# A change to a kernel

A Trainium2 kernel in Tile. Each change is traced through the code before it is run; then its result is given, and at the end why.

## The inputs

From the reference program:

~~~python
kernel_name = 'mk_prb_d1_jaxref_r4_ecfbfb'
def setup_inputs(seed: int=0):
    np.random.seed(seed)
    _w = jnp.asarray
    def _L0_attn_setup():
        import jax, jax.numpy as jnp
        import numpy as np
        DIM = 512
        HIDDEN = 704
        EPS = 1e-05
        key = jax.random.key(seed)
        ks = jax.random.split(key, 8)
        B, T = (4, 512)
        x = jax.random.normal(ks[0], (B, T, DIM), dtype=jnp.float32)
        Wk = jax.random.normal(ks[1], (HIDDEN, DIM), dtype=jnp.float32) / np.sqrt(DIM)
        Wr = jax.random.normal(ks[2], (HIDDEN, DIM), dtype=jnp.float32) / np.sqrt(DIM)
        Wv = jax.random.normal(ks[3], (DIM, HIDDEN), dtype=jnp.float32) / np.sqrt(HIDDEN)
        time_mix_k = jnp.ones((DIM,), dtype=jnp.float32)
        time_mix_r = jnp.ones((DIM,), dtype=jnp.float32)
        time_decay = jax.random.uniform(ks[4], (HIDDEN,), dtype=jnp.float32, minval=-0.1, maxval=-0.01)
        ln_gamma = jnp.ones((DIM,), dtype=jnp.float32)
        ln_beta = jnp.zeros((DIM,), dtype=jnp.float32)
        return {'x': x, 'time_mix_k': time_mix_k, 'time_mix_r': time_mix_r, 'Wk': Wk, 'Wr': Wr, 'Wv': Wv, 'time_decay': time_decay, 'ln_gamma': ln_gamma, 'ln_beta': ln_beta}
    _L0_attn_in = _L0_attn_setup()
    def _L0_ffn_setup():
        import jax, jax.numpy as jnp
        import numpy as np
        key = jax.random.key(seed)
        k1, k2, k3, k4, k5 = jax.random.split(key, 5)
        B, L, H, N = (2, 512, 512, 2048)
        x = jax.random.normal(k1, (B, L, H), dtype=jnp.float32)
        W0 = jax.random.normal(k2, (N, H), dtype=jnp.float32) * (1.0 / np.sqrt(H))
        bias0 = jax.random.normal(k3, (N,), dtype=jnp.float32) * 0.02
        W1 = jax.random.normal(k4, (H, N), dtype=jnp.float32) * (1.0 / np.sqrt(N))
        bias1 = jax.random.normal(k5, (H,), dtype=jnp.float32) * 0.02
        return {'x': x, 'W0': W0, 'bias0': bias0, 'W1': W1, 'bias1': bias1}
    _L0_ffn_in = _L0_ffn_setup()
    _d = {'L0_attn_x': _L0_attn_in['x'], 'L0_attn_time_mix_k': _L0_attn_in['time_mix_k'], 'L0_attn_time_mix_r': _L0_attn_in['time_mix_r'], 'L0_attn_Wk': _L0_attn_in['Wk'], 'L0_attn_Wr': _L0_attn_in['Wr'], 'L0_attn_Wv': _L0_attn_in['Wv'], 'L0_attn_time_decay': _L0_attn_in['time_decay'], 'L0_attn_ln_gamma': _L0_attn_in['ln_gamma'], 'L0_attn_ln_beta': _L0_attn_in['ln_beta'], 'L0_ffn_W0': _L0_ffn_in['W0'], 'L0_ffn_bias0': _L0_ffn_in['bias0'], 'L0_ffn_W1': _L0_ffn_in['W1'], 'L0_ffn_bias1': _L0_ffn_in['bias1']}
    _x0 = _d['L0_attn_x']
    _d['L0_attn_x'] = jax.random.normal(jax.random.fold_in(jax.random.key(seed), 1), (4, 1024, 512), dtype=_x0.dtype)
    del _x0
    return _d
~~~

## The kernel

This version passes the check below.

~~~python
from contextlib import ExitStack, nullcontext
import concourse.bass as bass
import concourse.tile as tile
from concourse import mybir
from concourse.masks import make_identity
from concourse._compat import with_exitstack
F16 = mybir.dt.float16
F32 = mybir.dt.float32
F32R = mybir.dt.float32r
AF = mybir.ActivationFunctionType
ALU = mybir.AluOpType
P = 128
EPS = 1e-5
@with_exitstack
def time_mix_and_gelu_ffn(
    ctx: ExitStack,
    tc: tile.TileContext,
    x: bass.AP,
    mix_k: bass.AP,
    mix_r: bass.AP,
    wkT: bass.AP,
    wrT: bass.AP,
    wvT: bass.AP,
    decay: bass.AP,
    gamma: bass.AP,
    beta: bass.AP,
    w0T: bass.AP,
    bias0: bass.AP,
    w1T: bass.AP,
    bias1: bass.AP,
    out: bass.AP,
):
    nc = tc.nc
    B, T, C = x.shape
    HID = wkT.shape[1]
    N = w0T.shape[1]
    TB = 512
    NS = TB // P
    NC = C // P
    NN = N // P
    Q = 32
    NF = HID // P
    H0 = NF * P
    HF = P // 2
    assert HID - H0 == HF
    blocks = [(b, t) for b in range(B) for t in range(0, T, TB)]
    def pool(name, bufs, **kw):
        return ctx.enter_context(tc.tile_pool(name=name, bufs=bufs, **kw))
    wide = pool("wide", 1)
    const = pool("const", 1)
    one = pool("one", 1)
    two = pool("two", 2)
    three = pool("three", 3)
    four = pool("four", 4)
    ps_mm = pool("ps_mm", 4, space=bass.MemoryType.PSUM)
    ps_e = pool("ps_e", 4, space=bass.MemoryType.PSUM)
    dram = pool("dram", 1, space=bass.MemoryType.DRAM)
    def load_x(i):
        b, t0 = blocks[i]
        xs = one.tile([P, NS, C], F32, tag="x", name=f"x_{i}")
        for s in range(NS):
            nc.sync.dma_start(xs[:, s, :], x[b, t0 + s * P : t0 + (s + 1) * P, :])
        return xs
    x_now = load_x(0)
    ident = const.tile([P, P], F32, name="ident")
    make_identity(nc, ident)
    nhalf = const.tile([P, NS], F32, name="nhalf")
    nc.vector.memset(nhalf, -0.5)
    eps_sb = const.tile([P, 1], F32, name="eps_sb")
    nc.vector.memset(eps_sb, EPS)
    mix_rows = const.tile([2 * NC, P], F32, name="mix_rows")
    late_rows = const.tile([NF + 1 + NN, P], F32, name="late_rows")
    nc.vector.memset(late_rows, 0.0)
    mix_sb = const.tile([P, 2 * NC], F32, name="mix_sb")
    rest_sb = const.tile([P, 2 * NC], F32, name="rest_sb")
    late_sb = const.tile([P, NF + 1 + NN], F32, name="late_sb")
    w_sb, b0_sb = late_sb[:, : NF + 1], late_sb[:, NF + 1 :]
    mk_sb, mr_sb = mix_sb[:, :NC], mix_sb[:, NC:]
    def rows(ap):
        return ap.rearrange("(c p) -> c p", p=P)
    nc.sync.dma_start(mix_rows[:NC], rows(mix_k))
    nc.sync.dma_start(mix_rows[NC:], rows(mix_r))
    wk_sb = [const.tile([P, HID], F32, name=f"wk_{c}") for c in range(NC)]
    wr_sb = [const.tile([P, HID], F32, name=f"wr_{c}") for c in range(NC)]
    for c in range(NC):
        nc.sync.dma_start(wk_sb[c], wkT[c * P : (c + 1) * P, :])
    nc.sync.dma_start(late_rows[:NF], rows(decay[:H0]))
    nc.sync.dma_start(late_rows[NF : NF + 1, :HF], decay[H0:].rearrange("(c p) -> c p", p=HF))
    nc.sync.dma_start(late_rows[NF + 1 :], rows(bias0))
    for c in range(NC):
        nc.sync.dma_start(wr_sb[c], wrT[c * P : (c + 1) * P, :])
    wv_sb = const.tile([P, NF + 1, C], F32, name="wv_sb")
    gamma_sb = const.tile([P, C], F32, name="gamma_sb")
    beta_sb = const.tile([P, C], F32, name="beta_sb")
    b1_sb = const.tile([P, C], F32, name="b1_sb")
    def split(hi, lo, raw):
        nc.scalar.copy(hi, raw)
        nc.vector.tensor_sub(lo, raw, hi.bitcast(F32))
    W0G = 512
    w0h = [wide.tile([P, N], F32R, name=f"w0h_{c}") for c in range(NC)]
    w0l = [wide.tile([P, N], F32R, name=f"w0l_{c}") for c in range(NC)]
    w1_dram = [dram.tile([P, 2, C], F32R, name=f"w1d_{n}") for n in range(NN)]
    def load_w0(g):
        for c in range(NC):
            raw = three.tile([P, W0G], F32, tag="raw", name=f"w0raw_{g}_{c}")
            cols = slice(g * W0G, (g + 1) * W0G)
            nc.sync.dma_start(raw, w0T[c * P : (c + 1) * P, cols])
            split(w0h[c][:, cols], w0l[c][:, cols], raw)
    def load_w1(i, n):
        if i == len(blocks) - 1 and n == NN - 1:
            parts = [
                three.tile([P, C], F32R, tag="raw", name=f"w1_{i}_{n}_{p}") for p in range(2)
            ]
            for p in range(2):
                nc.sync.dma_start(parts[p].bitcast(F32), w1_dram[n][:, p, :].bitcast(F32))
            return parts
        w1 = wide.tile([P, 2, C], F32R, tag="w1", name=f"w1_{i}_{n}", bufs=3)
        if i == 0:
            raw = three.tile([P, C], F32, tag="raw", name=f"w1raw_{n}")
            nc.sync.dma_start(raw, w1T[n * P : (n + 1) * P, :])
            split(w1[:, 0, :], w1[:, 1, :], raw)
            kept = nc.sync.dma_start(w1_dram[n].bitcast(F32), w1.bitcast(F32))
            if n == NN - 1:
                state["kept"] = kept
        else:
            nc.sync.dma_start(w1.bitcast(F32), w1_dram[n].bitcast(F32))
        return [w1[:, p, :] for p in range(2)]
    def load_late_constants():
        for h in range(NF):
            nc.sync.dma_start(wv_sb[:, h, :], wvT[h * P : (h + 1) * P, :])
        for half in range(2):
            nc.sync.dma_start(wv_sb[half * HF : (half + 1) * HF, NF, :], wvT[H0:, :])
        nc.sync.dma_start(gamma_sb, gamma.partition_broadcast(P))
        nc.sync.dma_start(beta_sb, beta.partition_broadcast(P))
        nc.sync.dma_start(b1_sb, bias1.partition_broadcast(P))
    xnT = const.tile([P, NC, TB + 1], F32, name="xnT")
    last = const.tile([P, NC, 1], F32, name="last")
    carry = const.tile([P, NF + 1], F32, name="carry")
    def rstd_of(var, name):
        n = var.shape[1]
        r = two.tile([P, n], F32, tag=f"rstd{n}", name=name)
        nc.gpsimd.tensor_scalar_add(r, var, EPS)
        nc.gpsimd.tensor_tensor(r, r, nhalf[:, :n], ALU.pow)
        return r
    def stats_of(mv, s, src, name):
        st6 = two.tile([P, 6], F32, tag="st6", name=name)
        nc.vector.bn_stats(st6, src)
        nc.vector.bn_aggr(mv[:, s, :], st6)
    def normalize(dst, src, mean, rstd):
        nc.vector.tensor_scalar(dst, src, mean, rstd, ALU.subtract, ALU.mult)
    def layernorm(i, xs):
        mv = two.tile([P, NS, 2], F32, tag="mv", name=f"mvx_{i}")
        for s in range(NS):
            stats_of(mv, s, xs[:, s, :], f"stx_{i}_{s}")
        rstd = rstd_of(mv[:, :, 1], f"rx_{i}")
        for s in range(NS):
            normalize(xs[:, s, :], xs[:, s, :], mv[:, s, 0:1], rstd[:, s : s + 1])
    def transposed(xn):
        src = xn.rearrange("p s (c i a) -> p s c i a", c=NC, a=Q)
        dst = xnT[:, :, 1:].rearrange("p c (s j b) -> p s c j b", s=NS, b=Q)
        for j in range(P // Q):
            for i in range(P // Q):
                nc.vector.transpose(
                    dst[i * Q : (i + 1) * Q, :, :, j, :],
                    src[j * Q : (j + 1) * Q, :, :, i, :],
                )
    def product(dst, w, cols, src, c):
        return nc.tensor.matmul(
            dst, w[c][:, cols], src, start=(c == 0), stop=(c == NC - 1)
        )
    def first_inputs(xs, behind):
        pts = [ps_e.tile([P, TB], F32, tag="pe", name=f"pt_0_{c}") for c in range(NC)]
        idle = ps_mm.tile([P, TB], F32, tag="mm", name="idle")
        small = ps_mm.tile([P, TB], F32, tag="mm", name="small")
        mix_t = small[:, : 2 * NC]
        edge_t = small[:, 2 * NC : 4 * NC].rearrange("p (c t) -> p c t", t=2)
        tail = ps_mm.tile([P, TB], F32, tag="mm", name="tail")
        late_t = tail[:, : NF + 1 + NN]
        mv = two.tile([P, NS, 2], F32, tag="mv", name="mvx_0")
        rstd = two.tile([P, NS], F32, tag=f"rstd{NS}", name="rx_0")
        shifts = const.tile([P, 2], F32, name="shifts")
        ends = const.tile([P, NC, 2], F32, name="ends")
        xk = one.tile([P, NC, TB], F32, tag="xk", name="xk_0")
        TH = TB // 2
        halves = slice(0, TH), slice(TH, TB)
        def busy(n):
            for _ in range(n):
                nc.tensor.matmul(idle[:, :P], ident, ident, start=True, stop=True)
        def stats(s):
            stats_of(mv, s, xs[:, s, :], f"stx_0_{s}")
        def deviations(s0):
            nc.scalar.activation(
                rstd[:, s0 : s0 + 2], mv[:, s0 : s0 + 2, 1], AF.Sqrt, bias=eps_sb
            )
        def inverses(s0):
            nc.vector.reciprocal(rstd[:, s0 : s0 + 2], rstd[:, s0 : s0 + 2])
        def normalized(s):
            x_s, r = xs[:, s, :], rstd[:, s : s + 1]
            if s % 2 == 1:
                shift = shifts[:, s // 2 : s // 2 + 1]
                nc.vector.scalar_tensor_tensor(
                    shift, mv[:, s, 0:1], -1.0, r, ALU.mult, ALU.mult
                )
                nc.scalar.activation(x_s, x_s, AF.Identity, bias=shift, scale=r)
            else:
                normalize(x_s, x_s, mv[:, s, 0:1], r)
        def turned(s):
            for c in range(NC):
                nc.tensor.transpose(
                    pts[c][:, s * P : (s + 1) * P], xs[:, s, c * P : (c + 1) * P], ident
                )
        def first_column(dst, m):
            part = two.tile([P, NC], F32, tag="part", name="part")
            nc.vector.tensor_mul(part, apart, m)
            nc.vector.tensor_add(dst, part, ends[:, :, 0])
        def mixed(kind, c, a, b):
            if kind == 0:
                dst = part = xk[:, c, max(a, 1) : b]
            else:
                ar = two.tile([P, TB], F32, tag="xx", name=f"ar_0_{c}")
                dst, part = xnT[:, c, 1 + max(a, 1) : 1 + b], ar[:, max(a, 1) : b]
            j = kind * NC + c
            one_ = nc.scalar.activation(
                part, pts[c][:, max(a, 1) : b], AF.Identity, scale=rest_sb[:, j : j + 1]
            )
            two_ = nc.vector.scalar_tensor_tensor(
                dst,
                pts[c][:, max(a, 1) - 1 : b - 1],
                mix_sb[:, j : j + 1],
                part,
                ALU.mult,
                ALU.add,
            )
            return one_, two_
        def products(c, part):
            for h, pk in enumerate(pks):
                product(pk[:, part], wk_sb, slice(h * P, (h + 1) * P), xk[:, c, part], c)
        with tc.manual_schedule(
            engines={nc.scalar.engine, nc.vector.engine, nc.tensor.engine}
        ):
            nc.scalar.activation(shifts[:, :1], eps_sb, AF.Sqrt)
            busy(11)
            stats(0)
            stats(1)
            deviations(0)
            inverses(0)
            normalized(1)
            normalized(0)
            nc.tensor.transpose(mix_t, mix_rows, ident[: 2 * NC, : 2 * NC])
            for c in range(NC):
                nc.tensor.transpose(
                    edge_t[:, c, :], xs[:2, 0, c * P : (c + 1) * P], ident[:2, :2]
                )
            turned(0)
            turned(1)
            busy(3)
            nc.scalar.copy(mix_sb, mix_t)
            nc.scalar.activation(rest_sb, mix_t, AF.Identity, bias=1.0, scale=-1.0)
            nc.scalar.copy(ends, edge_t)
            apart = two.tile([P, NC], F32, tag="apart", name="apart")
            nc.vector.tensor_sub(apart, ends[:, :, 1], ends[:, :, 0])
            first_column(xk[:, :, 0], mk_sb)
            pks = [ps_mm.tile([P, TB], F32, tag="mm", name=f"pk_0_{h}") for h in range(3)]
            mixed(0, 0, 0, TH)
            mixed(0, 1, 0, TH)
            stats(2)
            mixed(0, 2, 0, TH)
            stats(3)
            mixed(0, 3, 0, TH)
            deviations(2)
            inverses(2)
            normalized(3)
            normalized(2)
            for c in range(NC):
                if c == NC - 1:
                    turned(2)
                    turned(3)
                    nc.tensor.transpose(
                        late_t, late_rows, ident[: NF + 1 + NN, : NF + 1 + NN]
                    )
                products(c, halves[0])
            for c in range(NC):
                mixed(0, c, TH, TB)
                products(c, halves[1])
            first_column(xnT[:, :, 1], mr_sb)
            nc.scalar.copy(late_sb, late_t)
            for c in range(NC):
                scaled, added = mixed(1, c, 0, TB)
        behind.enter_context(tc.issue_after(scaled.ins))
        behind.enter_context(tc.issue_after(added.ins))
        x16s = []
        for c, pt in enumerate(pts):
            x16 = four.tile([P, TB], F16, tag="x16", name=f"x16_0_{c}")
            nc.scalar.copy(x16, pt)
            x16s.append(x16)
            nc.scalar.copy(last[:, c, :], pt[:, TB - 1 :])
        nc.scalar.activation(w_sb, w_sb, AF.Exp)
        nc.scalar.activation(w_sb, w_sb, AF.Exp, scale=-1.0)
        return x16s, xk, pks
    def mixed_inputs(i, behind):
        t0 = blocks[i][1]
        if t0 > 0:
            nc.gpsimd.tensor_copy(xnT[:, :, 0:1], last)
        x16s = []
        xk = one.tile([P, NC, TB], F32, tag="xk", name=f"xk_{i}")
        for c in range(NC):
            now = xnT[:, c, 1:]
            if t0 == 0:
                nc.vector.tensor_copy(xnT[:, c, 0:1], now[:, 1:2])
            x16 = four.tile([P, TB], F16, tag="x16", name=f"x16_{i}_{c}")
            with tc.issue_after(behind.ins):
                nc.scalar.copy(x16, now)
            x16s.append(x16)
            if t0 + TB < T:
                nc.gpsimd.tensor_copy(last[:, c, :], xnT[:, c, TB : TB + 1])
            xx = two.tile([P, TB], F32, tag="xx", name=f"xx_{i}_{c}")
            nc.vector.tensor_sub(xx, xnT[:, c, :TB], now)
            for dst, m in ((xk[:, c, :], mk_sb), (now, mr_sb)):
                nc.vector.scalar_tensor_tensor(
                    dst, xx, m[:, c : c + 1], now, ALU.mult, ALU.add
                )
        return x16s, xk
    def ffn_input(i, x16s):
        xf = wide.tile([P, NC, TB], F32R, tag="xf", name=f"xf_{i}")
        for c in range(NC):
            nc.vector.tensor_copy(xf[:, c, :], x16s[c])
        return xf
    def attention(i, xk, pks=()):
        b, t0 = blocks[i]
        def states(h, hw, pk):
            rk = two.tile([P, TB], F32, tag="rk", name=f"rk_{i}_{h}", bufs=1)
            nc.scalar.activation(rk[:hw], pk, AF.Relu)
            st = two.tile([P, TB], F32, tag="st", name=f"st_{i}_{h}")
            nc.vector.tensor_tensor_scan(
                st[:hw],
                w_sb[:hw, h : h + 1].to_broadcast([hw, TB]),
                rk[:hw],
                0.0 if t0 == 0 else carry[:hw, h : h + 1],
                ALU.mult,
                ALU.add,
            )
            if t0 + TB < T:
                nc.gpsimd.tensor_copy(carry[:hw, h : h + 1], st[:hw, TB - 1 : TB])
            return st
        def full_chunks():
            g = one.tile([P, NF, TB], F32, tag="g", name=f"g_{i}")
            for h in range(NF):
                cols = slice(h * P, (h + 1) * P)
                if h < len(pks):
                    pk = pks[h]
                else:
                    pk = ps_mm.tile([P, TB], F32, tag="mm", name=f"pk_{i}_{h}")
                    for c in range(NC):
                        product(pk, wk_sb, cols, xk[:, c, :], c)
                st = states(h, P, pk)
                pr = ps_mm.tile([P, TB], F32, tag="mm", name=f"pr_{i}_{h}")
                for c in range(NC):
                    state["pr"] = product(pr, wr_sb, cols, xnT[:, c, 1:], c)
                nc.vector.tensor_mul(g[:, h, :], st, pr)
            return g
        def tokens(ap, odd):
            return ap.rearrange("p (s two t) -> p s two t", two=2, t=P)[:, :, odd, :]
        def half_chunk():
            gh = one.tile([P, NS // 2, P], F32, tag="gh", name=f"gh_{i}")
            both = ps_e.tile([P, TB], F32, tag="pe", name=f"pkr_{i}")
            for c in range(NC):
                product(both[:HF], wk_sb, slice(H0, HID), xk[:, c, :], c)
                product(both[HF:], wr_sb, slice(H0, HID), xnT[:, c, 1:], c)
            st = states(NF, HF, both[:HF])
            for odd in range(2):
                nc.vector.tensor_mul(
                    gh[odd * HF : (odd + 1) * HF],
                    tokens(st[:HF], odd),
                    tokens(both[HF:], odd),
                )
            return gh
        return full_chunks, half_chunk
    def attention_out(i, g, gh, amid=lambda: None):
        b, t0 = blocks[i]
        pos = [ps_mm.tile([P, C], F32, tag="mm", name=f"po_{i}_{s}") for s in range(NS)]
        def full(s, first):
            for h in range(NF):
                nc.tensor.matmul(
                    pos[s],
                    g[:, h, s * P : (s + 1) * P],
                    wv_sb[:, h, :],
                    start=(first and h == 0),
                    stop=(not first and h == NF - 1),
                )
        def half(s, first):
            rows = slice(s % 2 * HF, (s % 2 + 1) * HF)
            nc.tensor.matmul(
                pos[s], gh[rows, s // 2, :], wv_sb[rows, NF, :], start=first, stop=not first
            )
        def residual(s):
            xr = two.tile([P, C], F32, tag="xres", name=f"xres_{i}_{s}")
            nc.sync.dma_start(xr, x[b, t0 + s * P : t0 + (s + 1) * P, :])
            mv = four.tile([P, 1, 2], F32, tag="mv1", name=f"mvy_{i}_{s}")
            stats_of(mv, 0, pos[s], f"sty_{i}_{s}")
            rstd = rstd_of(mv[:, :, 1], f"ry_{i}_{s}")
            z = four.tile([P, C], F32, tag="z", name=f"z_{i}_{s}")
            nc.vector.scalar_tensor_tensor(
                z, pos[s], mv[:, 0, 0:1], gamma_sb, ALU.subtract, ALU.mult
            )
            nc.vector.scalar_tensor_tensor(z, z, rstd, beta_sb, ALU.mult, ALU.add)
            nc.vector.tensor_add(z, z, xr)
            return z
        early, late = range(NS // 2), range(NS // 2, NS)
        for s in early:
            full(s, True)
        for s in early:
            half(s, False)
        for s in late:
            half(s, True)
        amid()
        zs = [residual(s) for s in early]
        for s in late:
            full(s, False)
        zs += [residual(s) for s in late]
        return zs
    def rounded(i, s, pe):
        e16 = four.tile([P, C], F16, tag="e16", name=f"e16_{i}_{s}")
        nc.vector.tensor_add(e16, pe, b1_sb)
        return e16
    def finish(i, s, z, e16):
        b, t0 = blocks[i]
        width = C // 2 if i == len(blocks) - 1 and s == NS - 1 else C
        for c0 in range(0, C, width):
            cols = slice(c0, c0 + width)
            state["added"] = nc.vector.tensor_add(z[:, cols], z[:, cols], e16[:, cols])
            nc.sync.dma_start(out[b, t0 + s * P : t0 + (s + 1) * P, cols], z[:, cols])
    def ffn(i, xf, between, state):
        pe = [ps_e.tile([P, C], F32, tag="pe", name=f"pe_{i}_{s}") for s in range(NS)]
        def up(n):
            pd = ps_mm.tile([P, TB], F32, tag="mm", name=f"pd_{i}_{n}")
            cols = slice(n * P, (n + 1) * P)
            for c in range(NC):
                for w in (w0h, w0l):
                    nc.tensor.matmul(
                        pd,
                        w[c][:, cols],
                        xf[:, c, :],
                        start=(c == 0 and w is w0h),
                        stop=(c == NC - 1 and w is w0l),
                    )
            d16 = two.tile([P, TB], F16, tag="d16", name=f"d16_{i}_{n}")
            state["gelu"] = nc.scalar.activation(d16, pd, AF.Gelu, bias=b0_sb[:, n : n + 1])
            d = wide.tile([P, TB], F32R, tag="d", name=f"d_{i}_{n}", bufs=4)
            nc.vector.tensor_copy(d, d16)
            return d
        def down(n, s, d, w1):
            for part in range(2):
                nc.tensor.matmul(
                    pe[s],
                    d[:, s * P : (s + 1) * P],
                    w1[part],
                    start=(n == 0 and part == 0),
                    stop=(n == NN - 1 and part == 1),
                )
        last = 4 if i == len(blocks) - 1 else 0
        AHEAD = 2
        waiting = [(up(n), load_w1(i, n)) for n in range(AHEAD)]
        for n in range(NN):
            if n in between:
                between[n]()
            if n + AHEAD < NN:
                waiting.append((up(n + AHEAD), load_w1(i, n + AHEAD)))
            if n < NN - last:
                operands = waiting.pop(0)
                for s in range(NS):
                    down(n, s, *operands)
        if last:
            with tc.manual_schedule(engines={nc.tensor.engine, nc.vector.engine}):
                for s in range(NS):
                    for n, operands in zip(range(NN - last, NN), waiting):
                        down(n, s, *operands)
                    finish(i, s, state["zs"][s], rounded(i, s, pe[s]))
        return pe
    state = {}
    behind = ExitStack()
    x16s, xk, pks = first_inputs(x_now, behind)
    xf = ffn_input(0, x16s)
    full_chunks, half_chunk = attention(0, xk, pks)
    g = full_chunks()
    with tc.issue_after(state["pr"].ins):
        gh = half_chunk()
    for i in range(len(blocks)):
        more = i + 1 < len(blocks)
        if i == 0:
            for grp in range(N // W0G):
                load_w0(grp)
            behind.close()
            load_late_constants()
        if more:
            with tc.issue_after(state["kept"].ins) if i == 1 else nullcontext():
                x_now = load_x(i + 1)
        def out_stage():
            state["zs"] = attention_out(i, g, gh)
        def next_norm():
            with tc.issue_after(added.ins) if added else nullcontext():
                layernorm(i + 1, x_now)
        def next_inputs():
            transposed(x_now)
            state["mixed"] = mixed_inputs(i + 1, state["gelu"])
        within = i == 0 or not more
        added = state.get("added")
        between = {0: out_stage} if within else {}
        if more:
            between[4] = next_norm
            between[9 if i == 0 else 7] = next_inputs
        pe = ffn(i, xf, between, state)
        if more:
            x16s, xk = state["mixed"]
            e16s = [rounded(i, s, pe[s]) for s in range(NS)]
            xf = ffn_input(i + 1, x16s)
            full_chunks, half_chunk = attention(i + 1, xk)
            next_gh = []
            if within:
                zs = state["zs"]
            else:
                zs = attention_out(i, g, gh, lambda: next_gh.append(half_chunk()))
            for s in range(NS):
                finish(i, s, zs[s], e16s[s])
            g = full_chunks()
            gh = next_gh[0] if next_gh else half_chunk()
_TRANSPOSED = {"L0_attn_Wk", "L0_attn_Wr", "L0_attn_Wv", "L0_ffn_W0", "L0_ffn_W1"}
_INS = [
    "L0_attn_x",
    "L0_attn_time_mix_k",
    "L0_attn_time_mix_r",
    "L0_attn_Wk",
    "L0_attn_Wr",
    "L0_attn_Wv",
    "L0_attn_time_decay",
    "L0_attn_ln_gamma",
    "L0_attn_ln_beta",
    "L0_ffn_W0",
    "L0_ffn_bias0",
    "L0_ffn_W1",
    "L0_ffn_bias1",
]
def kernel(**inputs):
    import numpy as np
    import concourse.bacc as bacc
    from concourse.bass_utils import run_bass_kernel_spmd
    nc = bacc.Bacc("TRN2", target_bir_lowering=False, num_devices=1)
    arrays, args = {}, []
    for name in _INS:
        a = np.asarray(inputs[name])
        a = np.ascontiguousarray(a.T if name in _TRANSPOSED else a)
        arrays[f"in_{name}"] = a
        args.append(
            nc.dram_tensor(
                f"in_{name}", a.shape, mybir.dt.from_np(a.dtype), kind="ExternalInput"
            ).ap()
        )
    shape = inputs["L0_attn_x"].shape
    args.append(nc.dram_tensor("out", shape, F32, kind="ExternalOutput").ap())
    with tile.TileContext(nc) as tc:
        time_mix_and_gelu_ffn(tc, *args)
    r = run_bass_kernel_spmd(nc, [arrays], core_ids=[0])
    return r.results[0]["out"]
~~~

## The check

Each version is built for the chip and then run in the instruction-level simulator with its race detector on. The run must end, and the outputs must be finite and agree with the reference within bounds. A version can fail by a data race, a semaphore race, a deadlock, NaN or inf, wrong values, a read of memory that it has not written, or a refusal by the build. The simulator fills memory that was never written with NaN and refuses most reads of bytes that still belong to an earlier tile. Tile gives a tile its slot at its first write; tiles of one tag take their slots in the order in which the code first writes them, while other ready work may be reordered; a deadlock over slots is found when the kernel is built.

## Change 1, to the kernel above

~~~diff
--- before.py
+++ after.py
@@ -431,50 +431,70 @@
             nc.sync.dma_start(out[b, t0 + s * P : t0 + (s + 1) * P, cols], z[:, cols])
     def ffn(i, xf, between, state):
         pe = [ps_e.tile([P, C], F32, tag="pe", name=f"pe_{i}_{s}") for s in range(NS)]
-        def up(n):
-            pd = ps_mm.tile([P, TB], F32, tag="mm", name=f"pd_{i}_{n}")
-            cols = slice(n * P, (n + 1) * P)
+        rows = slice(0, P // 2), slice(P // 2, P)
+        def product(pair, ws, srcs, start, stop):
+            for first in range(2):
+                for half in range(2):
+                    j = first ^ half
+                    nc.tensor.matmul(
+                        pair[j],
+                        ws[j][rows[half]],
+                        srcs[j][rows[half]],
+                        start=start and first == 0,
+                        stop=stop and first == 1,
+                    )
+        def up_pair(n):
+            pds = [
+                ps_mm.tile([P, TB], F32, tag="mm", name=f"pd_{i}_{m}") for m in (n, n + 1)
+            ]
             for c in range(NC):
                 for w in (w0h, w0l):
-                    nc.tensor.matmul(
-                        pd,
-                        w[c][:, cols],
-                        xf[:, c, :],
+                    product(
+                        pds,
+                        [w[c][:, m * P : (m + 1) * P] for m in (n, n + 1)],
+                        [xf[:, c, :]] * 2,
                         start=(c == 0 and w is w0h),
                         stop=(c == NC - 1 and w is w0l),
                     )
-            d16 = two.tile([P, TB], F16, tag="d16", name=f"d16_{i}_{n}")
-            state["gelu"] = nc.scalar.activation(d16, pd, AF.Gelu, bias=b0_sb[:, n : n + 1])
-            d = wide.tile([P, TB], F32R, tag="d", name=f"d_{i}_{n}", bufs=4)
-            nc.vector.tensor_copy(d, d16)
-            return d
-        def down(n, s, d, w1):
+            ds = []
+            for m, pd in zip((n, n + 1), pds):
+                d16 = two.tile([P, TB], F16, tag="d16", name=f"d16_{i}_{m}")
+                state["gelu"] = nc.scalar.activation(
+                    d16, pd, AF.Gelu, bias=b0_sb[:, m : m + 1]
+                )
+                d = wide.tile([P, TB], F32R, tag="d", name=f"d_{i}_{m}", bufs=4)
+                nc.vector.tensor_copy(d, d16)
+                ds.append(d)
+            return ds
+        def down(n, pair, d, w1):
             for part in range(2):
-                nc.tensor.matmul(
-                    pe[s],
-                    d[:, s * P : (s + 1) * P],
-                    w1[part],
+                product(
+                    [pe[s] for s in pair],
+                    [d[:, s * P : (s + 1) * P] for s in pair],
+                    [w1[part]] * 2,
                     start=(n == 0 and part == 0),
                     stop=(n == NN - 1 and part == 1),
                 )
         last = 4 if i == len(blocks) - 1 else 0
-        AHEAD = 2
-        waiting = [(up(n), load_w1(i, n)) for n in range(AHEAD)]
+        pairs = (0, 1), (2, 3)
+        waiting = list(zip(up_pair(0), [load_w1(i, n) for n in range(2)]))
         for n in range(NN):
             if n in between:
                 between[n]()
-            if n + AHEAD < NN:
-                waiting.append((up(n + AHEAD), load_w1(i, n + AHEAD)))
+            if n % 2 == 0 and n + 2 < NN:
+                w1s = [load_w1(i, m) for m in (n + 2, n + 3)]
+                waiting += zip(up_pair(n + 2), w1s)
             if n < NN - last:
                 operands = waiting.pop(0)
-                for s in range(NS):
-                    down(n, s, *operands)
+                for pair in pairs:
+                    down(n, pair, *operands)
         if last:
             with tc.manual_schedule(engines={nc.tensor.engine, nc.vector.engine}):
-                for s in range(NS):
+                for pair in pairs:
                     for n, operands in zip(range(NN - last, NN), waiting):
-                        down(n, s, *operands)
-                    finish(i, s, state["zs"][s], rounded(i, s, pe[s]))
+                        down(n, pair, *operands)
+                    for s in pair:
+                        finish(i, s, state["zs"][s], rounded(i, s, pe[s]))
         return pe
     state = {}
     behind = ExitStack()
~~~

### Trace

1. Hunks of the diff, in order (all inside `ffn`).
 - `rows` and a local `product`: each K=128 matmul becomes two K=64 matmuls, on partitions 0..63 and 64..127, and one call covers two PSUM tiles.
 - `up` becomes `up_pair`: two `pd` tiles (tag "mm", 4 slots), then two `d16` (2 slots) and two `d` (4 slots).
 - `down` takes a pair of `pe` tiles (tag "pe", 4 slots).
 - The driver loop calls `up_pair(n + 2)` and loads two `w1` on even n; tag "w1" has 3 slots.
 - The tail under `manual_schedule` runs by pairs, then finishes both members.

2. Names and shapes. The local `product` and `rows` shadow the outer ones only inside `ffn`; `attention` and `first_inputs` still use the outer `product`. `ws[j][rows[half]]` is [64,128], `srcs[j][rows[half]]` is [64,512], and the output is [128,512] fp32, one 2 KiB bank. For `w1[part]`, both the view `w1[:, p, :]` and the raw-tag tile accept the partition slice. Both operands start at the same partition, 0 or 64, which the Trainium skill's tensor engine page allows as a row position. All operands remain F32R as before. Closed.

3. Arithmetic of one `product` call. The two loops give:
 - first=0, half=0: j=0, M1 = pair[0], rows 0..63, start flag as passed.
 - first=0, half=1: j=1, M2 = pair[1], rows 64..127, start flag as passed.
 - first=1, half=0: j=1, M3 = pair[1], rows 0..63, no start.
 - first=1, half=1: j=0, M4 = pair[0], rows 64..127, no start.
 Each output gets both halves of K once, and each bank's first write alone has start. For `up_pair` there are NC × 2 = 8 calls, start only at c=0 with w0h, stop only at c=3 with w0l. For `down`, start is n=0 part 0, stop is n=15 part 1. The sums are complete if the writes land properly.

4. Do the writes land in an ordered way? M1 occupies the upper half of the array and writes bank A; M2 occupies the lower half and writes bank B. They share neither rows nor bank, so they run together, as intended. M3 needs rows 0..63, which M1 frees, and writes bank B. M2 is in rows 64..127 and also writes bank B. Nothing in M3's row use makes it wait for M2: the tensor engine page of the Trainium skill gives starts about 4 ns apart for distinct row groups, so M2 ends about when M1 does, slightly later, and M3 can begin as M1 leaves. M2's tail and M3's head can then be in bank B together.

5. The seam between calls. M4 writes bank A from rows 64..127. The next call's M1, for example c=0 with `w0l` after c=0 with `w0h`, writes bank A again from rows 0..63, adjacent in the queue. It waits for M3 to free rows 0..63, not for M4. So the same meeting occurs on bank A. The crossed order `j = first ^ half` separates the simultaneous pair but puts each bank's two row tiles back to back.

6. Could a semaphore or Tile dependency order M2 before M3? Both are TensorE instructions on one tile; no wait is written, and Tile leaves two TensorE instructions on one bank to queue order, which does not suffice across row tiles such as these. In-order starts and ends do not forbid overlap in between. The Trainium skill's PSUM page says different row tiles may not access one bank at the same time, that software must keep them apart, and that two such TensorE writes in one bank and quadrant were measured to raise the collision error. Both outputs here cover all 128 partitions and 512 columns, hence all four quadrants. The accumulation also reads and adds to the same words. The suspicion is followed to a failure.

7. Was this pattern already in the passing code? `half(s, ...)` uses K=64 as well: `half(0)` on rows 0..63 into `pos[0]`, `half(1)` on rows 64..127 into `pos[1]`, `half(2)`, `half(3)` likewise. Each `pos` tile sees only one half-row tile; its other matmuls, in `full`, take all 128 rows and so overlap every row group. `half_chunk` puts two column tiles in one bank, at partitions 0..63 and 64..127, with K=128; column tiles may share a bank on disjoint partitions. So no earlier place puts two different half-row tiles in one PSUM tile.

8. Slots of "w1". Before the loop w1 0 and 1 are held. At n=0, `load_w1` asks for 2 and 3 before `down(0)`: four wanted, three slots. Does load 3 lock up? Its first write waits for `down(0)`. `down(0)` needs `d_0` and w1 0, neither of which needs w1 3. With the non-manual scheduling in this region, ready work passes it: in block 0 the split of w1 3 waits while the Gelu of m=2 and 3 can proceed. Middle trip, n=6: loads 8 and 9, with 6 and 7 held; 9 waits for `down(6)`. Closed.

9. Last block. At n=10, loads 12 and 13; 13 waits for `down(10)`. At n=12, load 14 takes the slot freed by `down(11)` and 15 goes to the two raw tiles. `waiting` holds 12..15 at the manual block: w1 12, 13, 14 in three slots. No later load needs their slots. Closed.

10. Slots of "d" and "mm". d 0..3 fill four slots at n=0; `up_pair(4)` at n=2 follows `down(0)` and `down(1)`, which free two. pds 2 and 3 take "mm" slots after `pos` tiles, which `residual` frees without needing any later pd. `d16` has two slots, each freed by its `tensor_copy`. No cycle.

11. Edges. `between[9]` in block 0 uses `state["gelu"]` set by `up_pair(10)` at n=8, so it names Gelu 11; `between[7]` names Gelu 9. Both are issued earlier in program order. `state["kept"]` is set when n=15 is loaded at loop n=12 of block 0. Tail: `pe` 0 and 1 receive all of 12..15 before `finish`. Closed.

12. Weighing. The slots, flags, shapes and edges hold. The fault is two row tiles in one PSUM bank with only queue order between them, as M2 against M3 and M4 against the next M1, from the first `up_pair(0)` on. It is met on every call, so the forecast is a bank conflict reported as a data race. The remaining doubt is whether the simulator models row tiles closely enough to see the overlap.

Verdict before the run: it fails with a data race (chance of passing: 22 in 100).

### Result

The version failed with a data race.

~~~text
PsumBankConflict: PSUM bank conflict (core 0): PE WRITE(pd_0_1_480) and the earlier PE WRITE(pd_0_1_480) both use PSUM bank 3, partitions 0-31, and nothing orders them: the earlier instruction is PE instruction #98 and engine PE is only synchronized with PE instructions through #80. PSUM collision: two Tensor Engine matmuls from different row tiles (stationary operands at SBUF partitions 64 and 0, tiling mode 64x128) write the same PSUM bank quadrant (partitions 0-127 and 0-127) without ordering. The PE array runs different row tiles of one tiling mode concurrently; on trn2 this is NRT error 1004 (PSUM_COLLISION) at 4 or more fp32 columns per matmul and silently wrong sums at 1-2 columns.
Prior Instruction I-482 :  PE Matmult wait:S[DVE_49]>=58 out=[dt.float32@pd_0_1_480_set:[[512, 128], [1, 512]]] in=[dt.float32r@xf_0_308_set+131072:[[2048, 64], [1, 512]], dt.float32r@w0h_0_126_set+131200:[[2048, 64], [1, 128]]] start_tensor_calc=True stop_tensor_calc=False tile_size=(64, 128) tile_position=(64, 0) 
Current Instruction I-483 :  PE Matmult out=[dt.float32@pd_0_1_480_set:[[512, 128], [1, 512]]] in=[dt.float32r@xf_0_308_set:[[2048, 64], [1, 512]], dt.float32r@w0h_0_126_set+128:[[2048, 64], [1, 128]]] start_tensor_calc=False stop_tensor_calc=False tile_size=(64, 128) tile_position=(0, 0) 
~~~

## Trying a fix

Steps 4 and 5 found it: I-482 (PE #98, `tile_position=(64, 0)`) is M2, I-483 at `(0, 0)` is M3, both in `pd_0_1`, bank 3; PE waits cover only #80. A repair must order or avoid every row-tile change within a bank, M4-to-M1 seams included, in `down` too.

~~~diff
--- before.py
+++ after.py
@@ -433,8 +433,12 @@
         pe = [ps_e.tile([P, C], F32, tag="pe", name=f"pe_{i}_{s}") for s in range(NS)]
         rows = slice(0, P // 2), slice(P // 2, P)
-        def product(pair, ws, srcs, start, stop):
+        def product(pair, ws, srcs, start, stop, turn):
             for first in range(2):
+                if first == 1:
+                    for dst in pair:
+                        seen = two.tile([P, 1], F32, tag="part", name="seen")
+                        nc.vector.tensor_copy(seen, dst[:, :1])
                 for half in range(2):
-                    j = first ^ half
+                    j = first ^ half ^ turn
                     nc.tensor.matmul(
                         pair[j],
@@ -454,4 +458,5 @@
                         [w[c][:, m * P : (m + 1) * P] for m in (n, n + 1)],
                         [xf[:, c, :]] * 2,
+                        turn=int(w is w0l),
                         start=(c == 0 and w is w0h),
                         stop=(c == NC - 1 and w is w0l),
@@ -473,4 +478,5 @@
                     [d[:, s * P : (s + 1) * P] for s in pair],
                     [w1[part]] * 2,
+                    turn=part,
                     start=(n == 0 and part == 0),
                     stop=(n == NN - 1 and part == 1),
~~~

Each `tensor_copy` waits for its bank's first row tile, and the overlapping matmul after it waits for the copy. Alternating `turn` makes each seam repeat the same row tile in each bank, so queue order suffices. `seen` shares the slots of tag "part" and adds no SBUF. The copies have no later readers, so no slot cycle appears. The main risk is reading a partial sum before `stop`, which the Trainium skill's PSUM page allows when synchronised. Chance of passing: 80 in 100.

The patched version stopped with an error in the simulator.

~~~text
RuntimeError: Attempt to read from psum tensor pd_0_0_479 but that data is in the middle of an accumulation group. 
~~~

### A second try, on top of the first

The first cause is not refuted, but its patch fell short: the run stopped at a new line of that patch, so it does not show whether the conflict is closed. In the first `up_pair(0)` call, M1 opens `pd_0_0` with `start=True` and `stop` false. The `tensor_copy` into `seen` then reads that bank, while `stop` comes only at c=3 with `w0l`. The order was sound; the simulator refuses a PSUM read inside an open group. A repair can supply the same semaphore wait without touching PSUM. Both entries of `srcs` are one SBUF operand, read by M1 to M4. Rewriting one column of it in place, with its own values, must wait for M1 and M2, and M3 and M4 must wait for it. This serves `up_pair` and `down` alike, and `turn` still covers the seams.

~~~diff
--- before.py
+++ after.py
@@ -436,7 +436,6 @@
             for first in range(2):
                 if first == 1:
-                    for dst in pair:
-                        seen = two.tile([P, 1], F32, tag="part", name="seen")
-                        nc.vector.tensor_copy(seen, dst[:, :1])
+                    shared = srcs[0][:, :1]
+                    nc.vector.tensor_copy(shared, shared.bitcast(F32))
                 for half in range(2):
                     j = first ^ half ^ turn
~~~

The column write follows both earlier matmuls by their reads and precedes both later ones by theirs, so each change of row tile has a semaphore chain. Every accumulation group stays unread until `stop`. No tile or slot is added. The values are already F32R, so rewriting them should change nothing. Block 0's rewrite of `w1` also waits for its store to `w1_dram`, which waits for nothing later. The remaining doubts are the F32R rewrite and an unprinted rule on row tiles. Chance of passing: 82 in 100.

The patched version passed the check.

The run confirms that the rewritten column supplies an order the simulator accepts, with groups left open and values within bounds; the patched version was not run on a chip. The patch cures the fault and keeps the row-tile pairs. It gives up overlap at each change of row tile, and in `down` the second pair's column write also waits for the first pair's reads of the same `w1`. No further place needs mending.

## Why change 1 failed

The deciding rule is on the Trainium skill's PSUM page: software must keep different row tiles out of one bank at the same time. Before the change, full-height operands in `ffn` gave each bank one row position.

A chip would be expected to report the fault as well: the PSUM page measured error 1004 at 4 or more fp32 columns per matmul, and these write 512. This kernel itself was not run on a chip.

The trace in hindsight. The forecast was right. Steps 3 and 4 decided it, step 3 by listing the four matmuls and step 4 by seeing two of them meet in bank B. Step 6 supplied the rule that queue order does not suffice across row tiles (of one tiling mode, in one bank quadrant, as the message adds).

The result settles the doubt in step 12: the simulator does model row tiles.

The slot arguments of steps 8 to 10 rest partly on the scheduler letting ready work pass. The patched version keeps those tiles and loads and ran to the end, which bears them out.

The meeting in step 5 follows from the same rule but is not named by a message. The patched version closes it with `turn`, which no run tested alone.

To carry over. When a matmul is split by contraction rows into different row tiles, list the issue order for each PSUM bank and check that no two different row tiles of one tiling mode write one bank quadrant with only TensorE queue order between them; alternating banks inside a pair does not help if the next matmul returns to the bank just written from another row tile. If a wait is added for that order, check that it does not read a PSUM tile whose accumulation group is still open: the simulator refuses that read, though hardware allows it when synchronised.
